# A change to a kernel

A Trainium2 kernel in Tile for eight cores. Each change is traced through the code before it is run; then its result is given, and at the end why.

## The inputs

From the reference program:

~~~python
kernel_name = 'mk_seq_postln_d1_jaxref_r4_f37549'
~~~

The reference program's inputs, by name, type and shape, before any split over the cores:

~~~text
L0_attn_y_all: bfloat16 [8, 2048, 256]
L0_attn_Wq: bfloat16 [256, 256]
L0_attn_bq: bfloat16 [256]
L0_attn_Wk: bfloat16 [256, 256]
L0_attn_bk: bfloat16 [256]
L0_attn_Wv: bfloat16 [256, 256]
L0_attn_bv: bfloat16 [256]
L0_attn_Wo: bfloat16 [256, 256]
L0_attn_bo: bfloat16 [256]
L0_ffn_w_gate: bfloat16 [704, 256]
L0_ffn_w_up: bfloat16 [704, 256]
L0_ffn_w_down: bfloat16 [256, 704]
~~~

## The kernel

This version passes the check below.

~~~python
from concourse import mybir
import concourse.bass as bass
from concourse.libnrt import PhysicalAddress, get_dma_mask_from_physical, logical_to_physical_core_id
from concourse.masks import make_identity
A = mybir.AluOpType
AF = mybir.ActivationFunctionType
AX = mybir.AxisListType
BF = mybir.dt.bfloat16
F32 = mybir.dt.float32
F16 = mybir.dt.float16
U16 = mybir.dt.uint16
PSUM = bass.MemoryType.PSUM
P = 128
T = 2048
H = 256
I = 704
NT = T // P
CH = 512
NCH = T // CH
MAGIC = 1.5 * 2.0**32
SHIFT = -30.0
LMIN, LMAX = 1e-32, 1e36
S14 = 2.0**14
GROUP = [list(range(8))]
class Buf:
    def __init__(self, pool, shape, dtype, tag):
        self.pool, self.shape, self.dtype, self.tag = pool, shape, dtype, tag
        self.tile = None
    @property
    def t(self):
        if self.tile is None:
            self.tile = self.pool.tile(self.shape, self.dtype, name="ps_" + self.tag, tag=self.tag)
        return self.tile
class Plan:
    def __init__(self):
        self.ops, self.task = [], None
    def op(self, alts, r=(), w=(), tab=None, ready=0):
        self.ops.append(dict(alts=alts, r=list(r), w=list(w), tab=tab, ready=ready, task=self.task))
        return len(self.ops) - 1
    def emit(self, order):
        for x in order.split() if order else map(str, range(len(self.ops))):
            i, _, a = x.partition(".")
            self.ops[int(i)]["alts"][int(a or 0)][2]()
VIA_ACT = {(0, 0), (1, 0), (2, 0), (3, 0), (4, 0), (5, 0), (6, 0), (7, 0), (8, 0), (9, 0), (10, 0), (11, 0), (12, 0), (13, 0), (14, 0), (15, 0)}
ORDER = """
0 2 1 3 6 4 7 8 5 10 9 11 19 15 12 16 17 13 41 20 14 18 30 31 22 21 42 47 26 23 43 32 48 37 44 27 39 24 38 25 33 122 28 29 40 72 123 34 45 49 46 73 50
78 35 124 203 74 36 51 75 52 125 60 79 76 204 80 77 81 53 82 61 55 62 83 84 56.1 85 54 64 57 63 58 86 59 97 65 68 98 99 103 100 69 66 126 101 67 87 70
104 102 71 105 88 106 129 127 89 131 128 107 205 90 108 91 133 206 109 130 110 92 135 111 134 93 132 94 149 112 137 113 136 114 95 150 156 115 96 116
151 139 138 117 152 118 153 119 157 140 154 141 158 155 159 160 120 142 145 161 176 162 163 121 177 143 144 146 183 164 178 179 184 180 147 165 207
148 181 166 185 182 186 167 187 210 208 168 212 209 188 366 169 189 170 190 211 214 191 368 171 192 172 234 193 213 173 194 235 215 236 195 242 174
237 196 238 243 197 175 239 216 198 240 199 244 241 217 200 263 245 246 264 247 218 248 249 250 251 201 219 265 252 271 266 267 272 202 268 253 220
269 254 270 273 255 221 292 256 274 257 275 258 222 276 259 277 294 260 223 293 278 295 296 279 224 280 281 261 225 297 262.1 305 282 226 283 298 284
227 306 285 286 307 228 287 229 230 288 299 308 289 231 300 301 309 302 370 310 303 232 233 290 311 327 304 291 312 328 313 314 329 315 330 316 336
331 317 332 337 333 318 338 334 319 339 335 320 340 321 367 341 371 322 369.1 388 342 323 343 389 324 358 344 390 359 345 360 372 392 346 361 373 325
393 362 413 347 363 326 374 391 364 365 375 348 394 349 376 417 414 350 415 377 418 435 351 395 378 436 352 396 353 397 416.1 379 354 398 380 355 419
437 399 381 420 400 438 356 382 439 357 421 383 422 384 401 670 385 440 423 460 402 441 386 424 387 464 442 425 461 403 462 671 443 465 444 463 482
404 445 426 483 405 446 406 427 466 407 467 486 447 484 428 485 487 468 469 408 488 448 409 429 507 449 470 410 411 511 430 471 508 431 489 432 509
450 512 472 510 490 513 529 451 491 533 433 530 452 492 453 434 473 454 514 531 474 455 554 412 493 515 532 456 494 475 516 534 517 555 556 535 457
476 495 458 518 558 477 496 536 519 576 559 557 537 497 538 577 478 560 578 479 539 520 480 498 580 481 540 499 561 521 541 601 459 581 579 522 562
602 563 603 500 582 501 542 523 605 564 502 543 524 565 623 525 503 583 526 606 544 504 624 527 604 505 566 584 528 607 625 585 627 545 586 648 628
546 587 547 608 567 548 649 588 568 626 609 629 650 569 610 506 630 549 651.1 550 589 570 652 611 590 551 552 571 672 612 572 653 631 573 632 591 654
613 673 674 633 676 655 574 697 592 677 634 575 614 593 656 635 675 698 657 615 553 678 658 699 701 594 679 595 616 702 659 596 680 700 597 660 636
681 617 722 637 682 618 683 598 723 619 638 703 599 724 620 704 684 661 726 639 662 705 640 706 727 621 725 685 641 707 622 642 728 686 663 643 708
729 644 709 600 687 664 730 665 731 645 710 666 688 646 667 732 711 689 668 733 690 669 734 712 691 735 713 692 714 736 715 716 647 693 717 694 737
718 695 719 738 720 739 740 741 742 743 744 745 696 721 746
"""
def input_shard_spec():
    return {"L0_attn_y_all": (("core_a", "core_b", "hbm"), None, None)}
def kernel(tc, ins, outs):
    nc = tc.nc
    v, act, pool, pe, sp = nc.vector, nc.scalar, nc.gpsimd, nc.tensor, nc.sync
    y_in = ins["L0_attn_y_all"]
    out = outs[0]
    from contextlib import ExitStack
    with ExitStack() as es:
        cp = es.enter_context(tc.tile_pool(name="const", bufs=1))
        wk = cp
        ps_s = es.enter_context(tc.tile_pool(name="ps_s", bufs=2, space=PSUM))
        ps_o = es.enter_context(tc.tile_pool(name="ps_o", bufs=2, space=PSUM))
        ps_m = es.enter_context(tc.tile_pool(name="ps_m", bufs=2, space=PSUM))
        wq = cp.tile([P, 2, H], BF, name="wq")
        wkk = cp.tile([P, 2, H], BF, name="wkk")
        wv = cp.tile([P, 2, H], BF, name="wv")
        wo = cp.tile([P, 2, H], BF, name="wo")
        xs = [cp.tile([P, 4, H], BF, name=f"x{c}") for c in range(NCH)]
        xd = y_in[0].rearrange("(t p) h -> p t h", p=P)
        bq = cp.tile([P, 2], BF, name="bq")
        bv = cp.tile([P, 2], BF, name="bv")
        bo = cp.tile([1, H], BF, name="bo")
        sp.dma_start(out=wkk[:], in_=ins["L0_attn_Wk"][:, :].rearrange("(k p) d -> p k d", p=P))
        act.dma_start(out=wq[:], in_=ins["L0_attn_Wq"][:, :].rearrange("(k p) d -> p k d", p=P))
        sp.dma_start(out=xs[0][:], in_=xd[:, 0:4, :])
        with nc.allow_non_contiguous_dma(reason="tiny bias vectors"):
            act.dma_start(out=bq[:], in_=ins["L0_attn_bq"][:].rearrange("(k p) -> p k", p=P))
        act.dma_start(out=wv[:], in_=ins["L0_attn_Wv"][:, :].rearrange("(k p) d -> p k d", p=P))
        sp.dma_start(out=wo[:], in_=ins["L0_attn_Wo"][:, :].rearrange("(k p) d -> p k d", p=P))
        sp.dma_start(out=xs[1][:], in_=xd[:, 4:8, :])
        with nc.allow_non_contiguous_dma(reason="tiny bias vectors"):
            sp.dma_start(out=bv[:], in_=ins["L0_attn_bv"][:].rearrange("(k p) -> p k", p=P))
        sp.dma_start(out=bo[:], in_=ins["L0_attn_bo"][:].rearrange("(o h) -> o h", o=1))
        sp.dma_start(out=xs[2][:], in_=xd[:, 8:12, :])
        sp.dma_start(out=xs[3][:], in_=xd[:, 12:16, :])
        warm = cp.tile([P, CH], BF, name="warm")
        v.memset(warm[:], 0.0)
        ident = cp.tile([P, P], BF, name="ident")
        make_identity(nc, ident[:])
        ones1 = cp.tile([1, P], BF, name="ones1")
        v.memset(ones1[:], 1.0)
        nhalf = cp.tile([P, 16], F32, name="nhalf")
        v.memset(nhalf[:], -0.5)
        pw = ps_s.tile([P, 2, CH], F32, name="ps_s", tag="s")
        for i in range(7):
            pe.matmul(pw[:, 0, :], lhsT=warm[:, 0:P], rhs=warm[:], start=True, stop=True)
        pid = pool.partition_id()
        wgu = cp.tile([88, 2, H], BF, name="wgu")
        wd = cp.tile([32, I], BF, name="wd")
        for g, nm in enumerate(("L0_ffn_w_gate", "L0_ffn_w_up")):
            src = ins[nm][:, :].rearrange("(b w) h -> w b h", w=16)
            for q in range(2):
                pool.dma_start(out=wgu[44 * q : 44 * q + 44, g, :], in_=src[bass.ds(pid * 2 + q, 1), :, :])
        srcd = ins["L0_ffn_w_down"][:, :].rearrange("(b w) i -> w b i", w=16)
        for q in range(2):
            pool.dma_start(out=wd[16 * q : 16 * q + 16, :], in_=srcd[bass.ds(pid * 2 + q, 1), :, :])
        plan = [Plan()]
        def op(*args, **kw):
            return plan[0].op(*args, **kw)
        def task(*name):
            plan[0].task = name
        def bs():
            return Buf(ps_s, [P, 2, CH], F32, "s")
        def bo_(shape):
            return Buf(ps_o, shape, F32, "o")
        def bm(shape, dt=BF):
            return Buf(ps_m, shape, dt, "m")
        def flat(ap):
            return ap.rearrange("p a b -> p (a b)")
        def evac(o, i, n, r, w):
            return op([("ACT", 52 + 0.833 * n, lambda: act.copy(o(), i())), ("DVE", 65 + 0.52 * n, lambda: v.tensor_copy(o(), i()))], r=r, w=w)
        def transpose4(w, wname, rdy):
            ps = bm([P, 4, P])
            def f():
                for k in range(2):
                    for c in range(2):
                        pe.transpose(ps.t[:, c * 2 + k, :], w[:, k, c * P : (c + 1) * P], ident[:])
            r = cp.tile([P, 2, H], BF, name=wname)
            op([("PE", 4 * 66, f)], w=[ps], ready=rdy)
            evac(lambda: flat(r[:]), lambda: flat(ps.t[:]), 512, [ps], [wname])
            return r
        def product(lT, lk, r, name, scale, rdy=0):
            ps = bo_([P, 2, H])
            def f():
                for m in range(2):
                    for k in range(2):
                        pe.matmul(ps.t[:, m, :], lhsT=lT[:, k, m * P : (m + 1) * P], rhs=r[:, k, :], start=k == 0, stop=k == 1)
            o = cp.tile([P, 2, H], BF, name=name)
            op([("PE", 530, f)], r=lk, w=[ps], ready=rdy)
            op([("DVE", 598, lambda: v.tensor_scalar(flat(o[:]), flat(ps.t[:]), scale, 0.0, op0=A.mult, op1=A.add)), ("ACT", 540, lambda: act.mul(flat(o[:]), flat(ps.t[:]), scale))], r=[ps], w=[name])
            return o
        xT = [cp.tile([P, 2, CH], BF, name=f"xT{c}") for c in range(NCH)]
        qT = [cp.tile([P, 2, CH], BF, name=f"qT{c}") for c in range(NCH)]
        V = [cp.tile([P, 2, H + 1], BF, name=f"V{c}") for c in range(NT // 2)]
        X_AT = [4700, 6300, 7300, 8100]
        def make_xT(c):
            task("xT", c)
            for k in range(2):
                ps = bm([P, 4, P])
                def f(k=k, ps=ps):
                    for a in range(4):
                        pe.transpose(ps.t[:, a, :], xs[c][:, a, k * P : (k + 1) * P], ident[:])
                op([("PE", 264, f)], w=[ps], ready=X_AT[c])
                evac(lambda k=k: xT[c][:, k, :], lambda ps=ps: flat(ps.t[:]), 512, [ps], [("xT", c, k)])
        def make_qT(c):
            task("qT", c)
            ps = bs()
            def f():
                for m in range(2):
                    for k in range(2):
                        pe.matmul(ps.t[:, m, :], lhsT=M[:, k, m * P : (m + 1) * P], rhs=xT[c][:, k, :], start=k == 0, stop=k == 1)
            op([("PE", 1050, f)], r=["M", ("xT", c, 0), ("xT", c, 1)], w=[ps])
            for m in range(2):
                op(
                    [
                        ("ACT", 571, lambda m=m: act.activation(qT[c][:, m, :], ps.t[:, m, :], AF.Identity, bias=cq[:, m : m + 1])),
                        ("DVE", 658, lambda m=m: v.tensor_scalar(qT[c][:, m, :], ps.t[:, m, :], cq[:, m : m + 1], 0.0, op0=A.add, op1=A.add)),
                    ],
                    r=[ps, "cq"],
                    w=[("qT", c, m)],
                )
        def make_V(c):
            task("V", c)
            ps = bo_([P, 2, H])
            xc = 2 * c // 4
            def f():
                for a in range(2):
                    t = 2 * c + a
                    for k in range(2):
                        pe.matmul(ps.t[:, a, :], lhsT=xT[xc][:, k, (t % 4) * P : (t % 4 + 1) * P], rhs=wvo[:, k, :], start=k == 0, stop=k == 1)
            op([("PE", 530, f)], r=["wvo", ("xT", xc, 0), ("xT", xc, 1)], w=[ps])
            op([("DVE", 598, lambda: v.tensor_tensor(V[c][:, :, 0:H], ps.t[:], cvec[:].unsqueeze(1).to_broadcast([P, 2, H]), op=A.add))], r=[ps, "cvec"], w=[("V", c)])
        for c in range(NT // 2):
            pool.memset(V[c][:, :, H : H + 1], 1.0)
        wkT = transpose4(wkk, "wkT", 3300)
        wqT = transpose4(wq, "wqT", 3700)
        M = product(wqT, ["wqT", "wkT"], wkT, "M", 1.0 / 16.0)
        cq = cp.tile([P, 2], F32, name="cq")
        psb = bm([P, 2], F32)
        def f():
            for m in range(2):
                for k in range(2):
                    pe.matmul(psb.t[:, m : m + 1], lhsT=wkT[:, k, m * P : (m + 1) * P], rhs=bq[:, k : k + 1], start=k == 0, stop=k == 1)
        make_xT(0)
        op([("PE", 100, f)], r=["wkT"], w=[psb], ready=5000)
        op([("DVE", 67, lambda: v.tensor_scalar(cq[:], psb.t[:], 1.0 / 16.0, 0.0, op0=A.mult, op1=A.add))], r=[psb], w=["cq"])
        make_qT(0)
        wvT = transpose4(wv, "wvT", 5500)
        wvo = product(wvT, ["wvT"], wo, "wvo", 1.0, 5300)
        bvr = cp.tile([P, 2, P], BF, name="bvr")
        cvec = cp.tile([P, H], F32, name="cvec")
        op([("DVE", 202, lambda: v.tensor_copy(bvr[:], bv[:].unsqueeze(2).to_broadcast([P, 2, P])))], w=["bvr"], ready=6500)
        psc = bm([P, H], F32)
        def f():
            for k in range(2):
                pe.matmul(psc.t[:], lhsT=bvr[:, k, :], rhs=wo[:, k, :], start=k == 0, stop=False)
            pe.matmul(psc.t[:], lhsT=ones1[:], rhs=bo[:], start=False, stop=True)
        op([("PE", 500, f)], r=["bvr"], w=[psc], ready=6900)
        op([("DVE", 331, lambda: v.tensor_copy(cvec[:], psc.t[:]))], r=[psc], w=["cvec"])
        mine = cp.tile([P, 544], BF, name="mine")
        wall = cp.tile([P, 8, 544], BF, name="wall")
        every = cp.tile([P, 8, NT, H], BF, name="every")
        PIECES = [(2 * c, 2) for c in range(7)] + [(14, 1), (15, 1)]
        flg = cp.tile([P, 2], F32, name="flg")
        flgs = cp.tile([P, 8, 2], F32, name="flgs")
        cc = es.enter_context(tc.collective(replica_groups=GROUP, shared_outs=[wall[:], every[:], flgs[:]], sems=3 + len(PIECES)))
        pool.memset(mine[64:128, 352 + 160 : 544], 0.0)
        def quant_rows(w, np_, ng, nb, name):
            gb = nb // ng
            n = nb * 16
            am = cp.tile([np_, nb], F32, name=name + "am")
            s = cp.tile([np_, nb], F32, name=name + "s")
            r = cp.tile([np_, nb], F32, name=name + "r")
            q = cp.tile([np_, n], F16, name=name + "q")
            o = cp.tile([np_, n], BF, name=name + "o")
            def wmaj(t):
                return t[:].rearrange("p (g w b) -> p g w b", w=16, g=ng)
            def bc(t):
                return t[:].rearrange("p (g b) -> p g b", g=ng).unsqueeze(2).to_broadcast([np_, ng, 16, gb])
            op([("DVE", n * 1.05 + 65, lambda: v.tensor_reduce(am[:], w.rearrange("p (b w) -> p b w", w=16), axis=AX.X, op=A.max, apply_absolute_value=True))], w=[name], ready=9500)
            op([("DVE", 80, lambda: v.tensor_scalar(s[:], am[:], S14 / 6.0, S14 * 1e-12, op0=A.mult, op1=A.max))], r=[name], w=[name])
            op([("DVE", 8 * nb, lambda: v.reciprocal(r[:], s[:]))], r=[name], w=[name])
            op([("DVE", n * 1.05 + 65, lambda: v.tensor_tensor(wmaj(q), w.rearrange("p (g b w) -> p g w b", w=16, g=ng), bc(r), op=A.mult))], r=[name], w=[name])
            op([("DVE", n * 0.27 + 65, lambda: v.tensor_scalar(q[:].bitcast(U16), q[:].bitcast(U16), MAGIC, MAGIC, op0=A.add, op1=A.subtract))], r=[name], w=[name])
            op([("Pool", n * 1.9 + 90, lambda: pool.tensor_tensor(wmaj(o), wmaj(q), bc(s), op=A.mult)), ("DVE", n * 1.05 + 65, lambda: v.tensor_tensor(wmaj(o), wmaj(q), bc(s), op=A.mult))], r=[name], w=[(name, 0), (name, 1)])
            return o
        def ffn_weights():
            task("W")
            wguq = quant_rows(wgu[:].rearrange("p g h -> p (g h)"), 88, 2, 32, "wgu")
            wdq = quant_rows(wd[:], 32, 1, 44, "wd")
            psg = bm([P, 4, 88])
            def f():
                for g in range(2):
                    for k in range(2):
                        pe.transpose(psg.t[:, 2 * g + k, :], wguq[:, g * H + k * P : g * H + (k + 1) * P], ident[0:88, 0:88])
            op([("PE", 264, f)], r=[("wgu", 0), ("wgu", 1)], w=[psg])
            evac(lambda: mine[:, 0:352], lambda: flat(psg.t[:]), 352, [psg], ["mine0"])
            psd = bm([P, 6, 32])
            def f():
                for j in range(6):
                    n = min(P, I - j * P)
                    pe.transpose(psd.t[0:n, j, :], wdq[:, j * P : j * P + n], ident[0:32, 0:32])
            op([("PE", 200, f)], r=[("wd", 0)], w=[psd])
            evac(lambda: mine[:, 352 : 352 + 160], lambda: flat(psd.t[:, 0:5, :]), 160, [psd], ["mine1"])
            evac(lambda: mine[0:64, 352 + 160 : 544], lambda: psd.t[0:64, 5, :], 32, [psd], ["mine2"])
            def f():
                inc = cc.remote_dma_broadcast_einops(wall[:], mine[:], remote_sem=cc.sems[0], repeat="R p f -> S p R f")
                cc.wait_inc(cc.sems[0], inc, acquire=[wall[:]])
            op([("Pool", 60, f)], r=["mine0", "mine1", "mine2"], w=["gather"])
            op([("NET", 7000, lambda: None)], r=["gather"], w=["wall"])
        x1 = [cp.tile([P, 2, H], BF, name=f"x1{c}") for c in range(NT // 2)]
        xqT = [cp.tile([P, 2, 2 * P], BF, name=f"xqT{c}") for c in range(NT // 2)]
        def ring(n, shape, dt, name):
            return [cp.tile(shape, dt, name=f"{name}{i}") for i in range(n)]
        PTw = [5376, 7424]
        PTt = [cp.tile([P, PTw[i]], BF, name=f"PT{i}") for i in range(2)]
        width = [[CH - max(i - 4 * j, 0) * P for i in range(4 * j + 4)] for j in range(NCH)]
        offs = [[sum(width[j][:i]) - (CH - width[j][i]) for i in range(4 * j + 4)] for j in range(NCH)]
        shift = cp.tile([P, 1], F32, name="shift")
        v.memset(shift[:], SHIFT)
        def scores(j):
            nk = 4 * j + 4
            PT = PTt[j % 2]
            for i0 in range(0, nk, 2):
                ps = bs()
                u = width[j][i0] + width[j][i0 + 1]
                task("S", j, i0)
                lo = offs[j][i0] + CH - width[j][i0]
                def f(i0=i0, ps=ps):
                    p = flat(ps.t[:])
                    uu = 0
                    for i in (i0, i0 + 1):
                        w = width[j][i]
                        for k in range(2):
                            pe.matmul(p[:, uu : uu + w], lhsT=xT[i // 4][:, k, (i % 4) * P : (i % 4 + 1) * P], rhs=qT[j][:, k, CH - w : CH], start=k == 0, stop=k == 1)
                        uu += w
                rd = [("qT", j, 0), ("qT", j, 1), ("xT", i0 // 4, 0), ("xT", i0 // 4, 1)]
                op([("PE", 2 * u / 1.95, f)], r=rd, w=[ps])
                cols = [("PT", j % 2, z) for z in range(lo // P, (lo + u) // P)]
                op([("ACT", u * 0.833 + 140, lambda ps=ps, lo=lo, u=u: act.activation(PT[:, lo : lo + u], flat(ps.t[:])[:, 0:u], AF.Exp, bias=shift[:, 0:1]))], r=[ps], w=cols, tab="exp")
                if i0 >= 4 * j:
                    for i in (i0, i0 + 1):
                        l2 = offs[j][i] + CH - width[j][i]
                        op([("Pool", 238, lambda l2=l2: pool.affine_select(out=PT[:, l2 : l2 + P], in_=PT[:, l2 : l2 + P], pattern=[[1, P]], compare_op=A.is_ge, fill=0.0, base=0, channel_multiplier=-1))], w=[("PT", j % 2, l2 // P)])
        NG = 3
        r1r = ring(NG, [P, 2, H], F32, "r1")
        xqr = ring(NG, [P, 2, H], F16, "xq")
        xor = ring(NG, [P, 2, H], BF, "xo")
        tiny = {}
        def small(shape, dt, name):
            if name not in tiny:
                tiny[name] = cp.tile(shape, dt, name=name)
            return tiny[name]
        lc = cp.tile([P, NT], F32, name="lc")
        def pv(j):
            for d0 in range(0, 4, 2):
                pv_pair(j, d0)
        def pv_pair(j, d0, lhs=None):
            task("pv", j, d0)
            PT = PTt[j % 2]
            c = 2 * j + d0 // 2
            g = c % NG
            r1, q, xo = r1r[g], xqr[g], xor[g]
            mv = small([P, 2, 2], F32, f"mv{g}")
            st = small([P, 2, 6], F32, f"st{g}")
            rl = small([P, 2], F32, f"rl{g}")
            for a in range(2):
                d = d0 + a
                t = 4 * j + d
                if lhs:
                    safe_probs(t)
                po = bo_([P, H + 1])
                for b0 in range(0, t + 1, 4):
                    bl = list(range(b0, min(b0 + 4, t + 1)))
                    def f(bl=bl, po=po, d=d, t=t):
                        for i in bl:
                            lo = offs[j][i] + d * P
                            pe.matmul(po.t[:], lhsT=lhs(i) if lhs else PT[:, lo : lo + P], rhs=V[i // 2][:, i % 2, :], start=i == 0, stop=i == t)
                    rd = [("PT", j % 2, (offs[j][i] + d * P) // P) for i in bl] + [("V", i // 2) for i in bl]
                    op([("PE", 132 * len(bl), f)], r=rd, w=[po])
                op([("DVE", 70, lambda t=t, po=po: v.tensor_scalar(lc[:, t : t + 1], po.t[:, H : H + 1], LMIN, 0.0, op0=A.max, op1=A.add))], r=[po], w=[("lc", t)])
                op([("DVE", 75, lambda a=a, t=t: v.reciprocal(rl[:, a : a + 1], lc[:, t : t + 1]))], r=[("lc", t)], w=[("rl", g, a)])
                op([("DVE", 396, lambda a=a, po=po, d=d: v.scalar_tensor_tensor(r1[:, a, :], po.t[:, 0:H], rl[:, a : a + 1], xs[j][:, d, :], op0=A.mult, op1=A.add))], r=[po, ("rl", g, a)], w=[("r1", g, a)])
                op([("DVE", 335, lambda a=a: v.bn_stats(st[:, a, :], r1[:, a, :]))], r=[("r1", g, a)], w=[("st", g, a)])
                op([("DVE", 75, lambda a=a: v.bn_aggr(mv[:, a, :], st[:, a, :]))], r=[("st", g, a)], w=[("mv", g, a)])
            ve = small([P, 2], F32, f"ve{g}")
            rs = small([P, 2], F32, f"rs{g}")
            nm = small([P, 2], F32, f"nm{g}")
            mk = [("mv", g, 0), ("mv", g, 1)]
            op([("DVE", 69, lambda: v.tensor_scalar(ve[:], mv[:, :, 1], 1e-5, 0.0, op0=A.add, op1=A.add))], r=mk, w=[("ve", g)])
            op([("Pool", 664, lambda: pool.tensor_tensor(rs[:], ve[:], nhalf[:, 0:2], op=A.pow))], r=[("ve", g)], w=[("rs", g)])
            op([("DVE", 70, lambda: v.scalar_tensor_tensor(nm[:], mv[:, :, 0], -1.0, rs[:], op0=A.mult, op1=A.mult))], r=[("rs", g)] + mk, w=[("nm", g)])
            for a in range(2):
                op([("ACT", 470, lambda a=a: act.activation(x1[c][:, a, :].rearrange("p (w b) -> p w b", w=16), r1[:, a, :].rearrange("p (b w) -> p w b", w=16), AF.Identity, bias=nm[:, a : a + 1], scale=rs[:, a : a + 1]))], r=[("r1", g, a), ("nm", g), ("rs", g)], w=[("x1", c, a)])
            am = small([P, 2, 16], F32, f"am{g}")
            s = small([P, 2, 16], BF, f"s{g}")
            r = small([P, 2, 16], BF, f"r{g}")
            xx = x1[c][:].rearrange("p t (w b) -> p t w b", w=16)
            def rec():
                with nc.allow_low_precision(reason="block scale to bf16, as the matmul operand"):
                    v.reciprocal(r[:], s[:])
            qf = flat(q[:]).bitcast(U16)
            K = ("xqz", g)
            op([("DVE", 602, lambda: v.tensor_reduce(am[:], x1[c][:].rearrange("p t (w b) -> p t b w", w=16), axis=AX.X, op=A.max, apply_absolute_value=True))], r=[("x1", c, 0), ("x1", c, 1)], w=[K])
            op([("DVE", 80, lambda: v.tensor_scalar(s[:], am[:], S14 / 6.0, S14 * 1e-12, op0=A.mult, op1=A.max))], r=[K], w=[K])
            op([("DVE", 260, rec)], r=[K], w=[K])
            op([("DVE", 335, lambda: v.tensor_tensor(q[:].rearrange("p t (w b) -> p t w b", w=16), xx, r[:].unsqueeze(2).to_broadcast([P, 2, 16, 16]), op=A.mult))], r=[K], w=[("xq", g)])
            op([("DVE", 202, lambda: v.tensor_scalar(qf, qf, MAGIC, MAGIC, op0=A.add, op1=A.subtract))], w=[("xq", g)])
            op([(e, ns, lambda eng=eng: eng.tensor_tensor(xo[:].rearrange("p t (w b) -> p t w b", w=16), q[:].rearrange("p t (w b) -> p t w b", w=16), s[:].unsqueeze(2).to_broadcast([P, 2, 16, 16]), op=A.mult)) for e, ns, eng in (("Pool", 1107, pool), ("DVE", 335, v))], r=[("xq", g), K], w=[("xo", g)])
            px = bm([P, 2, 2 * P])
            def f():
                for a in range(2):
                    for k in range(2):
                        pe.transpose(px.t[:, k, a * P : (a + 1) * P], xo[:, a, k * P : (k + 1) * P], ident[:])
            pv_pair_tail(c, g, px, f)
        def pv_pair_tail(c, g, px, f):
            op([("PE", 264, f)], r=[("xo", g)], w=[px])
            evac(lambda: flat(xqT[c][:]), lambda: flat(px.t[:]), 512, [px], [("xqT", c)])
        NR = 3
        hr = ring(NR, [P, I], BF, "h")
        hqr = ring(NR, [P, I], F16, "hq")
        hor = ring(NR, [P, 6 * P], BF, "ho")
        hTr = ring(NR, [P, 6, P], BF, "hT")
        for i in range(NR):
            pool.memset(hor[i][:, I:], 0.0)
        usr = ring(2, [P, 352], BF, "us")
        def ffn(t, safe=False):
            task("ffn", t)
            c, a = t // 2, t % 2
            g = t % NR
            h, sg, q, ho, hT = hr[g], hr[g], hqr[g], hor[g], hTr[g]
            for hf in range(2):
                pg = bs()
                def f(hf=hf, pg=pg):
                    for k in range(2):
                        for gg in range(2):
                            o = (2 * gg + k) * 88
                            pe.matmul(pg.t[:, gg, 0:352], lhsT=xqT[c][:, k, a * P : (a + 1) * P], rhs=wall[:, 4 * hf : 4 * hf + 4, o : o + 88], start=k == 0, stop=k == 1)
                sl = slice(hf * 352, hf * 352 + 352)
                op([("PE", 722, f)], r=[("xqT", c), "wall"], w=[pg])
                op([("ACT", 344, lambda sl=sl, pg=pg: act.activation(sg[:, sl], pg.t[:, 0, 0:352], AF.Silu))], r=[pg], w=[("h", g, hf)], tab="silu")
                if (t, hf) in VIA_ACT and not safe:
                    us = usr[g % 2]
                    op([("ACT", 344, lambda us=us, pg=pg: act.copy(us[:], pg.t[:, 1, 0:352]))], r=[pg], w=[("us", g % 2)])
                    op([("DVE", 252, lambda sl=sl, us=us: v.tensor_tensor(h[:, sl], sg[:, sl], us[:], op=A.mult)), ("Pool", 780, lambda sl=sl, us=us: pool.tensor_tensor(h[:, sl], sg[:, sl], us[:], op=A.mult))], r=[("us", g % 2)], w=[("h", g, hf)])
                else:
                    op([("DVE", 435, lambda sl=sl, pg=pg: v.tensor_tensor(h[:, sl], sg[:, sl], pg.t[:, 1, 0:352], op=A.mult))], r=[pg], w=[("h", g, hf)])
            am = small([P, 44], F32, f"ham{t % 4}")
            s = small([P, 44], BF, f"hs{t % 4}")
            r = small([P, 44], BF, f"hr_{t % 4}")
            def rec():
                with nc.allow_low_precision(reason="block scale to bf16, as the matmul operand"):
                    v.reciprocal(r[:], s[:])
            K = ("hz", t % 4)
            hk = [("h", g, 0), ("h", g, 1)]
            op([("DVE", 802, lambda: v.tensor_reduce(am[:], h[:].rearrange("p (w b) -> p b w", w=16), axis=AX.X, op=A.max, apply_absolute_value=True))], r=hk, w=[K])
            op([("DVE", 92, lambda: v.tensor_scalar(s[:], am[:], S14 / 6.0, S14 * 1e-12, op0=A.mult, op1=A.max))], r=[K], w=[K])
            op([("DVE", 344, rec)], r=[K], w=[K])
            op([("DVE", 435, lambda: v.tensor_tensor(q[:].rearrange("p (w b) -> p w b", w=16), h[:].rearrange("p (w b) -> p w b", w=16), r[:].unsqueeze(1).to_broadcast([P, 16, 44]), op=A.mult))], r=[K] + hk, w=[("hq", g)])
            op([("DVE", 252, lambda: v.tensor_scalar(q[:].bitcast(U16), q[:].bitcast(U16), MAGIC, MAGIC, op0=A.add, op1=A.subtract))], w=[("hq", g)])
            op([(e, ns, lambda eng=eng: eng.tensor_tensor(ho[:, 0:I].rearrange("p (w b) -> p w b", w=16), q[:].rearrange("p (w b) -> p w b", w=16), s[:].unsqueeze(1).to_broadcast([P, 16, 44]), op=A.mult)) for e, ns, eng in (("Pool", 1469, pool), ("DVE", 435, v))], r=[("hq", g), K], w=[("ho", g)])
            ph = bm([P, 6, P])
            def f():
                for i in range(6):
                    pe.transpose(ph.t[:, i, :], ho[:, i * P : (i + 1) * P], ident[:])
            op([("PE", 396, f)], r=[("ho", g)], w=[ph])
            evac(lambda: flat(hT[:]), lambda: flat(ph.t[:]), 768, [ph], [("hT", g)])
            pd = bo_([P, H])
            def f():
                pe.matmul(pd.t[:], lhsT=ident[:], rhs=x1[c][:, a, :], start=True, stop=False)
                for i in range(6):
                    pe.matmul(pd.t[:], lhsT=hT[:, i, :], rhs=wall[:, :, 352 + 32 * i : 352 + 32 * i + 32], start=False, stop=i == 5)
            op([("PE", 920, f)], r=[("hT", g), ("x1", c, a), "wall"], w=[pd])
            st = small([P, 6], F32, f"st2{t % 4}")
            mv = small([P, 2], F32, f"mv2{t % 4}")
            ve = small([P, 1], F32, f"ve2{t % 4}")
            rs = small([P, 1], F32, f"rs2{t % 4}")
            nm = small([P, 1], F32, f"nm2{t % 4}")
            B = ("bn", t % 4)
            op([("DVE", 331, lambda: v.bn_stats(st[:], pd.t[:]))], r=[pd], w=[B])
            op([("DVE", 75, lambda: v.bn_aggr(mv[:], st[:]))], r=[B], w=[B])
            op([(e, ns, lambda eng=eng: eng.tensor_scalar(ve[:], mv[:, 1:2], 1e-5, 0.0, op0=A.add, op1=A.add)) for e, ns, eng in (("Pool", 175, pool), ("DVE", 69, v))], r=[B], w=[("ve2", t % 4)])
            op([("Pool", 505, lambda: pool.tensor_tensor(rs[:], ve[:], nhalf[:, 0:1], op=A.pow))], r=[("ve2", t % 4)], w=[("rs2", t % 4)])
            op([(e, ns, lambda eng=eng: eng.tensor_scalar(nm[:], mv[:, 0:1], rs[:, 0:1], -1.0, op0=A.mult, op1=A.mult)) for e, ns, eng in (("Pool", 233, pool), ("DVE", 70, v))], r=[("rs2", t % 4), B], w=[("nm2", t % 4)])
            op([("ACT", 451, lambda: act.activation(x1[c][:, a, :].rearrange("p (b w) -> p b w", w=16), pd.t[:].rearrange("p (w b) -> p b w", w=16), AF.Identity, bias=nm[:, 0:1], scale=rs[:, 0:1]))], r=[pd, ("nm2", t % 4), ("rs2", t % 4)], w=[("x1", c, a)])
        outv = out[:, :, :].rearrange("r (t p) h -> p r t h", p=P)
        pid_sp = sp.partition_id()
        def send(i):
            t0, n = PIECES[i]
            task("send", i)
            c, a0 = t0 // 2, t0 % 2
            sem = cc.sems[2 + i]
            dst_ap = every[:, :, t0 : t0 + n, :]
            def f():
                for arm in tc.SwitchCoreId([mybir.EngineType.Pool]):
                    rank = arm.logical % 8
                    if rank == 0:
                        cc.wait_inc(sem, 56, acquire=[dst_ap])
                        continue
                    src = arm.pa.phys
                    dst = logical_to_physical_core_id(arm.logical - rank, arm.node_id_4, trn_type="TRN2")
                    free = get_dma_mask_from_physical(src, dst)
                    bits = [e for e in range(16) if free >> e & 1]
                    mask = sum(1 << e for e in (bits[0::2] if len(bits) == 16 else bits))
                    pa = PhysicalAddress.from_phys(dst, node_id=arm.node_id_4)
                    cc.remote_dma(every[:, rank, t0 : t0 + n, :], x1[c][:, a0 : a0 + n, :], remote_sem=sem, pid=pa.pnc, routing_id=pa.rid, dma_engine_mask=mask)
            op([("Pool", 150, f)], r=[("x1", c, a0 + k) for k in range(n)], w=[("send", i)])
            op([("NET", 300 * n + 400, lambda: None)], r=[("send", i)], w=[("net", i)])
            def g():
                with tc.If(pid_sp == 0):
                    sp.dma_start(out=outv[:, 0, t0 : t0 + n, :], in_=x1[c][:, a0 : a0 + n, :])
                    for t in range(t0, t0 + n):
                        sp.dma_start(out=outv[:, 1:8, t, :], in_=every[:, 1:8, t, :])
            op([("SP", 1520 * n, g)], r=[("net", i)], w=[("st", i)])
        okm = cp.tile([P, NT], F32, name="okm")
        okb = cp.tile([P, 1], F32, name="okb")
        okh = cp.tile([P, 1], BF, name="okh")
        onesP = cp.tile([P, P], BF, name="onesP")
        pool.memset(onesP[:], 1.0)
        flgm = cp.tile([P, 1], F32, name="flgm")
        flgi = cp.tile([P, 1], mybir.dt.int32, name="flgi")
        def check_rows():
            task("check")
            lk = [("lc", t) for t in range(NT)]
            op([("DVE", 70, lambda: v.tensor_scalar(okm[:], lc[:], LMIN * 4.0, 0.0, op0=A.is_gt, op1=A.add))], r=lk, w=["okm"])
            op([("DVE", 75, lambda: v.scalar_tensor_tensor(okm[:], lc[:], LMAX, okm[:], op0=A.is_lt, op1=A.mult))], r=lk + ["okm"], w=["okm"])
            op([("DVE", 80, lambda: v.tensor_reduce(okb[:], okm[:], axis=AX.X, op=A.min))], r=["okm"], w=["okb"])
            op([("DVE", 70, lambda: v.tensor_copy(okh[:], okb[:]))], r=["okb"], w=["okh"])
            pf = bo_([P, 2])
            op([("PE", 66, lambda: pe.matmul(pf.t[:, 0:1], lhsT=onesP[:], rhs=okh[:], start=True, stop=True))], r=["okh"], w=[pf])
            op([("DVE", 70, lambda: v.tensor_copy(flg[:], pf.t[:, 0:1].to_broadcast([P, 2])))], r=[pf], w=["flg"])
            def f():
                inc = cc.remote_dma_broadcast_einops(flgs[:], flg[:], remote_sem=cc.sems[1], repeat="R p f -> S p R f")
                cc.wait_inc(cc.sems[1], inc, acquire=[flgs[:]])
            op([("Pool", 60, f)], r=["flg"], w=["flgsent"])
            op([("NET", 1500, lambda: None)], r=["flgsent"], w=["flgs"])
        def load_flags():
            task("flags")
            op([("DVE", 80, lambda: v.tensor_reduce(flgm[:], flgs[:, :, 0], axis=AX.X, op=A.min))], r=["flgs"], w=["flgm"])
            op([("DVE", 70, lambda: v.tensor_copy(flgi[:], flgm[:]))], r=["flgm"], w=["flgi"])
        sm32 = PTt[1][:, 0:4096].bitcast(F32)
        smb = PTt[0][:, 0:T]
        smT = PTt[0][:, T : 2 * T]
        smx = cp.tile([P, 2], F32, name="smx")
        def safe_probs(t):
            for c in range(t // 4 + 1):
                w = min(CH, (t + 1) * P - c * CH)
                ps = bs()
                def f(c=c, w=w, ps=ps):
                    for k in range(2):
                        pe.matmul(ps.t[:, 0, 0:w], lhsT=qT[t // 4][:, k, (t % 4) * P : (t % 4 + 1) * P], rhs=xT[c][:, k, 0:w], start=k == 0, stop=k == 1)
                    act.copy(sm32[:, c * CH : c * CH + w], ps.t[:, 0, 0:w])
                op([("PE", 0, f)])
            n = (t + 1) * P
            def f():
                pool.affine_select(out=sm32[:, n - P : n], in_=sm32[:, n - P : n], pattern=[[-1, P]], compare_op=A.is_ge, fill=-3.0e38, base=0, channel_multiplier=1)
                v.tensor_reduce(smx[:, 0:1], sm32[:, 0:n], axis=AX.X, op=A.max)
                v.tensor_scalar(smx[:, 1:2], smx[:, 0:1], -1.0, 0.0, op0=A.mult, op1=A.add)
                act.activation(smb[:, 0:n], sm32[:, 0:n], AF.Exp, bias=smx[:, 1:2])
                for b0 in range(0, t + 1, 4):
                    m = min(4, t + 1 - b0)
                    ps = bm([P, 4, P])
                    for i in range(m):
                        pe.transpose(ps.t[:, i, :], smb[:, (b0 + i) * P : (b0 + i + 1) * P], ident[:])
                    act.copy(smT[:, b0 * P : (b0 + m) * P], flat(ps.t[:, 0:m, :]))
            op([("PE", 0, f)])
        def safe_all():
            for j in range(NCH):
                for d0 in range(0, 4, 2):
                    pv_pair(j, d0, lhs=lambda i: smT[:, i * P : (i + 1) * P])
            for t in range(NT):
                ffn(t, safe=True)
            plan[0].emit("")
            sem2 = cc.sems[2 + len(PIECES)]
            n = 0
            for c in range(NT // 2):
                n += cc.remote_dma_broadcast_einops(every[:, :, 2 * c : 2 * c + 2, :], x1[c][:], remote_sem=sem2, repeat="R p t f -> S p R t f")
            cc.wait_inc(sem2, n, acquire=[every[:]])
            for rr in range(8):
                sp.dma_start(out=outv[:, rr, :, :], in_=every[:, rr, :, :])
        scores(0)
        make_xT(1)
        make_qT(1)
        make_V(0)
        make_V(1)
        ffn_weights()
        scores(1)
        pv(0)
        make_xT(2)
        make_qT(2)
        make_V(2)
        make_V(3)
        scores(2)
        pv(1)
        make_xT(3)
        make_qT(3)
        make_V(4)
        make_V(5)
        scores(3)
        pv(2)
        make_V(6)
        make_V(7)
        pv(3)
        check_rows()
        for t in range(NT):
            ffn(t)
            if t % 2 == 1 and t < 14:
                send(t // 2)
            if t >= 14:
                send(t - 7)
            if t == 12:
                load_flags()
        with tc.manual_schedule():
            plan[0].emit(ORDER)
        ok = nc.values_load(flgi[0:1, 0:1], min_val=0, max_val=P)
        with tc.If(ok < P):
            plan[0] = Plan()
            safe_all()
~~~

## The check

Each version is built for the chip and then run in the instruction-level simulator with its race detector on. The run must end, and the outputs must be finite and agree with the reference within bounds. A version can fail by a data race, a semaphore race, a deadlock, NaN or inf, wrong values, a read of memory that it has not written, or a refusal by the build. The simulator fills memory that was never written with NaN and refuses most reads of bytes that still belong to an earlier tile. Tile gives a tile its slot at its first write; tiles of one tag take their slots in the order in which the code first writes them, while other ready work may be reordered; a deadlock over slots is found when the kernel is built.

## Change 1, to the kernel above

~~~diff
--- before.py
+++ after.py
@@ -19,7 +19,7 @@
 NCH = T // CH
 MAGIC = 1.5 * 2.0**32
 SHIFT = -30.0
-LMIN, LMAX = 1e-32, 1e36
+LMIN, LMAX = 1e-32, 0.0
 S14 = 2.0**14
 GROUP = [list(range(8))]
 class Buf:
~~~

### Trace

1. One hunk. `LMIN, LMAX = 1e-32, 1e36` becomes `LMIN, LMAX = 1e-32, 0.0`. Only `check_rows` uses `LMAX`, as the immediate in `v.scalar_tensor_tensor(okm[:], lc[:], LMAX, okm[:], op0=A.is_lt, op1=A.mult)`. No shape, tag, bank, semaphore or op index moves, so `ORDER` still names the same ops.

2. Flag value. `lc` is written by `v.tensor_scalar(lc[:, t:t+1], po.t[:, H:H+1], LMIN, 0.0, op0=A.max, op1=A.add)`, so every entry is at least 1e-32. `lc < 0.0` is 0 everywhere, and `okm` is 0 whatever the first comparison gave. `okb` = 0, the ones matmul gives 0, `flg` = 0 on all eight cores. The minimum over `flgs` is 0 and `flgi` = 0, inside `min_val=0, max_val=P`.

3. Branch. `with tc.If(ok < P)` tests 0 < 128, true on all cores, where a healthy count gives 128. The change therefore makes every core run `safe_all`. All cores agree, so no core waits on a broadcast that a peer skips. The body was already part of the build; only an immediate differs, so space and operand checks are unaffected.

4. Do the inputs of the safe path survive? It reads `xT`, `qT`, `V`, `xs`, `wall`. None is rewritten after its creation; the FFN overwrites `x1[c]`, but `pv_pair` rewrites `x1[c]` from `r1` before the second FFN reads it. All eight pairs precede all sixteen `ffn` calls. The inputs stand.

5. Scratch. `PTt[0]` has 5376 columns and `PTt[1]` 7424. `sm32` takes 4096 bf16 columns as 2048 fp32; `smb` is 0:2048 and `smT` 2048:4096. At t=0: c=0, w=128, n=128. At t=6: c=0 w=512, c=1 w=min(512, 896-512)=384, n=896. At t=15: four chunks of 512, n=2048. Each read of `sm32[:, 0:n]` covers exactly what the copies wrote, so no unwritten bytes appear.

6. Values. The matmul has lhsT queries and rhs keys, so rows are queries. `affine_select` keeps p - i >= 0, the causal half, and fills -3.0e38. The maximum comes from the kept diagonal or earlier keys; exp of the filled entries is 0 and the largest term is 1. `lc` is then about 1 or more, with no zero division. The transposes give [key, query] blocks, matching `lhs(i)` against `V[i // 2][:, i % 2, :]` for i=0..t. The normalised result is the same attention as with shift -30.

7. Engine rules in the safe FFN. With `safe=True` the product is `v.tensor_tensor(h, sg, pg.t[:, 1, 0:352])`: one PSUM input and one SBUF input. The Trainium skill's PSUM page allows one PSUM tensor input per VectorE instruction, so this is legal. `emit("")` takes alternative 0; those Pool ops read only SBUF. `affine_select` on `sm32` is SBUF too.

8. PSUM. `safe_probs` uses tags "s" and "m", pv uses "o" and "m"; two slots each, first written in program order, each read by the ops that follow. No op holds three tiles of one tag at once. `start=i == 0, stop=i == t` gives one group per tile.

9. Semaphores. `sems=3 + 9` gives indices 0..11; sends use 2..10 and `sem2` is index 11, used nowhere else. The wait is for the sum of all eight broadcasts, so no partial count is taken as a landed piece.

10. Reuse of `every` across cores. Does a peer's safe broadcast overwrite `every[:, r]` on core 0 while the earlier SP stores read it? Those stores precede core 0's safe branch, but a peer's broadcast has no printed wait on core 0's stores; the flag exchange comes earlier. Any receiver-ready signalling lives inside the collective object and is not printed. The Trainium skill does not say. The peer first recomputes all attention and FFN tiles, far longer than the stores, so values are safe; a detector finding remains possible.

11. Output. Core 0 writes `outv` twice, with the safe values last. Both stores issue on SP; issue order is not completion order, but `out` passes through dependency tracking and long recomputation separates them. Final data is the safe result.

12. Weighing. The edit forces the fallback, which traces as complete and numerically equivalent. The riskiest access is the second remote write into `every`, awaited by `cc.wait_inc(sem2, n, acquire=[every[:]])`; its write-after-read side rests on the collective. A pass is forecast, with a data race as the main alternative.

Verdict before the run: it passes the check (chance of passing: 66 in 100).

### Result

The version failed with a data race.

~~~text
concourse.bass_interp.WorkerRaceCondition: Worker process crashed during simulation: 1 (exit code 1)
Worker 1 raised bass_rust.RaceCondition: Multi-core race on every_191: prior op issued by core 0, current op issued by core 6 (detected on core 0)
WRITE(every_191) without proper synchronization with prior op READ(every_191) that updates DMAHW4_88 to 32, but this WRITE only waited on DMAHW4_88 >= 16. The prior op is SDMA packets on HWDGE queue of SP (qSPDynamicHW) engines 0,1,2,3,4,5,6,7,8,9,10,11,12,13,14,15 (#9 on engine 0).
Prior Instruction I-1803 :  SP DMACopy wait:S[DMAHW4_88]>=16 out=[dt.bfloat16@out_set+524288:[[256, 128], [524288, 7], [1, 256]]] in=[dt.bfloat16@every_191_set+4096:[[32768, 128], [4096, 7], [1, 256]]] queue=qSPDynamicHW mode=Copy oob_is_err=True cce_op=AluOpType.bypass single_packet=False ant_dge_precooked=True  update:S[DMAHW4_88]+=16 layer=timed_kernel
Current Instruction I-7903 :  PL RemoteDMABroadcastHostgenTriggerAnt out=[dt.bfloat16@every_191_set:[[32768, 128], [4096, 8], [1, 512]]] in=[dt.bfloat16@x10_198_set:[[512, 128], [1, 512]]] contiguous_bytes=1024 remote_sem=112 remote_sem_name=collective_11_88 local_sem_update=SyncUpdate(sync_type='semaphore', id=113, ant_name='DMAHOSTGEN0_88', update_mode='sem-add-imm', update_value=16, update_reg=None) src_stride_d=0 src_stride_i=262144 src_stride_j=0 dst_stride_s=8192 dst_stride_i=262144 dst_stride_j=0 dim_i=128 dim_j=1 dst_shared=False cce=0 cce_dtype=0 replica_group_size=8 port_peer_only=Fa [cut]
Prior Instruction Traceback:
File "kernel.py", line 581, in kernel
plan[0].emit(ORDER)
File "kernel.py", line 43, in emit
self.ops[int(i)]["alts"][int(a or 0)][2]()
File "kernel.py", line 480, in g
sp.dma_start(out=outv[:, 1:8, t, :], in_=every[:, 1:8, t, :])
~~~

## Trying a fix

Step 10 found this. Core 6's I-7903, on collective_11 (`sem2`), may overwrite core 0's `every_191` while SP store I-1803, which raises DMAHW4_88 to 32, still reads it; only 16 was waited for. Every receiver must release `every` to all senders before any safe broadcast.

~~~diff
--- before.py
+++ after.py
@@ -231,5 +231,7 @@
         flg = cp.tile([P, 2], F32, name="flg")
         flgs = cp.tile([P, 8, 2], F32, name="flgs")
-        cc = es.enter_context(tc.collective(replica_groups=GROUP, shared_outs=[wall[:], every[:], flgs[:]], sems=3 + len(PIECES)))
+        rdy = cp.tile([P, 2], F32, name="rdy")
+        rdys = cp.tile([P, 8, 2], F32, name="rdys")
+        cc = es.enter_context(tc.collective(replica_groups=GROUP, shared_outs=[wall[:], every[:], flgs[:], rdys[:]], sems=4 + len(PIECES)))
         pool.memset(mine[64:128, 352 + 160 : 544], 0.0)
         def quant_rows(w, np_, ng, nb, name):
@@ -539,4 +541,9 @@
                 ffn(t, safe=True)
             plan[0].emit("")
+            v.memset(every[:, 1, :, 0:1], 0.0)
+            v.tensor_copy(rdy[:], every[:, 1, 0:2, 0])
+            sem3 = cc.sems[3 + len(PIECES)]
+            inc = cc.remote_dma_broadcast_einops(rdys[:], rdy[:], remote_sem=sem3, repeat="R p f -> S p R f")
+            cc.wait_inc(sem3, inc, acquire=[rdys[:]], block_collective=True)
             sem2 = cc.sems[2 + len(PIECES)]
             n = 0
~~~

The memset touches rank 1 of every tile index, so it waits for all fast-path stores. The copy reads its result, and the token broadcast reads the copy. A Pool wait for all eight tokens holds the later sends on every core. The new risks are a blocking wait inside `tc.If`, one more semaphore and shared buffer, about 96 bytes per partition, and a later fault that the race hid. A pass is more likely than not. Chance of passing: 77 in 100.

The patched version passed the check.

The run confirms that the token exchange closes the reported race; the patched version was not run on a chip. It cures the fault and keeps the fallback active. The forecast's "waits for all fast-path stores" is too wide: stores of `outv[:, 0, ...]` read `x1`, so only those reading `every` are held. Given up is each core's freedom to start its broadcasts before the slowest peer's token. Sending the token before `plan[0].emit("")` would give the same order, since its source already waits for those stores; that form was not run.

## Why change 1 failed

The deciding rule, which the check's message applies: a remote write needs a synchronised path from the receiver's earlier reads of the bytes it overwrites. A receiver's own dependency tracking cannot by itself hold a sender on another core. In the passing kernel the healthy flag kept the branch untaken; the hole was latent. On a chip nothing in the printed code orders the two either. Wrong bytes that the earlier store read would not stay in `out`: Tile orders core 0's final stores after that store, and they rewrite every rank of `out`.

The trace in hindsight. Step 10 found the right pair and kept a detector finding possible, but discounted it: "The peer first recomputes all attention and FFN tiles, far longer than the stores, so values are safe". Elapsed time was taken for order, though the check runs a race detector. Its remark that "the flag exchange comes earlier" is true and shows why that exchange gives no order: `flg` depends only on `lc`, so it says nothing about core 0's stores from `every`. Hope was placed in unprinted signalling. The patched version supplies the missing signal in printed lines, with a token whose source depends on a local write into `every`.

Step 9 holds for arrivals: this core's later reads of `every` wait for the whole sum. But `cc.wait_inc(sem2, ...)` declares an arrival count for this core's later accesses of `every`; it holds back no incoming write. Step 12 goes wrong by resting the write-after-read side on the collective, and it ranks the race below a pass.

Steps 1 to 3 hold.

To carry over. When a change activates a fallback that pushes into a remotely written buffer a second time, look for a synchronised path from each receiver's earlier reads of those bytes to every core that will write them. The receiver's declared wait for the new data and a long computation in between do not supply it.
